# A change to a kernel

A Trainium2 kernel in Tile for eight cores. Each change is traced through the code before it is run; then its result is given, and at the end why.

## The inputs

From the reference program:

~~~python
kernel_name = 'mk_seq_postln_d1_jaxref_r4_96a1fb'
_drawn_inputs = setup_float32
def setup_float32(seed: int=0):
    np.random.seed(seed)
    _w = jnp.asarray
    def _L0_attn_setup():
        import jax, jax.numpy as jnp
        import numpy as np
        B, T, D, H = (4, 512, 256, 16)
        HD = D // H
        NEG = -np.finfo(np.float32).max
        key = jax.random.key(0)
        ks = jax.random.split(key, 9)
        s = 1.0 / np.sqrt(D)
        return {'x': jax.random.normal(ks[0], (B, T, D), jnp.float32), 'wq': jax.random.normal(ks[1], (D, D), jnp.float32) * s, 'bq': jax.random.normal(ks[2], (D,), jnp.float32) * 0.02, 'wk': jax.random.normal(ks[3], (D, D), jnp.float32) * s, 'bk': jax.random.normal(ks[4], (D,), jnp.float32) * 0.02, 'wv': jax.random.normal(ks[5], (D, D), jnp.float32) * s, 'bv': jax.random.normal(ks[6], (D,), jnp.float32) * 0.02, 'wo': jax.random.normal(ks[7], (D, D), jnp.float32) * s, 'bo': jax.random.normal(ks[8], (D,), jnp.float32) * 0.02}
    _L0_attn_in = _L0_attn_setup()
    def _L0_ffn_setup():
        import jax, jax.numpy as jnp
        import numpy as np
        D_MODEL = 256
        D_FF = 1024
        NUM_EXPERTS = 8
        B, N = (16, 256)
        key = jax.random.key(0)
        ks = jax.random.split(key, 7)
        s_in = 1.0 / np.sqrt(D_MODEL)
        s_ff = 1.0 / np.sqrt(D_FF)
        return {'x': jax.random.normal(ks[0], (B, N, D_MODEL), dtype=jnp.float32), 'Wr': jax.random.uniform(ks[1], (D_MODEL, NUM_EXPERTS), jnp.float32, -s_in, s_in), 'br': jax.random.uniform(ks[2], (NUM_EXPERTS,), jnp.float32, -s_in, s_in), 'W1': jax.random.uniform(ks[3], (NUM_EXPERTS, D_MODEL, D_FF), jnp.float32, -s_in, s_in), 'b1': jax.random.uniform(ks[4], (NUM_EXPERTS, D_FF), jnp.float32, -s_in, s_in), 'W2': jax.random.uniform(ks[5], (NUM_EXPERTS, D_FF, D_MODEL), jnp.float32, -s_ff, s_ff), 'b2': jax.random.uniform(ks[6], (NUM_EXPERTS, D_MODEL), jnp.float32, -s_ff, s_ff)}
    _L0_ffn_in = _L0_ffn_setup()
    _d = {'L0_attn_x': _L0_attn_in['x'], 'L0_attn_wq': _L0_attn_in['wq'], 'L0_attn_bq': _L0_attn_in['bq'], 'L0_attn_wk': _L0_attn_in['wk'], 'L0_attn_bk': _L0_attn_in['bk'], 'L0_attn_wv': _L0_attn_in['wv'], 'L0_attn_bv': _L0_attn_in['bv'], 'L0_attn_wo': _L0_attn_in['wo'], 'L0_attn_bo': _L0_attn_in['bo'], 'L0_ffn_Wr': _L0_ffn_in['Wr'], 'L0_ffn_br': _L0_ffn_in['br'], 'L0_ffn_W1': _L0_ffn_in['W1'], 'L0_ffn_b1': _L0_ffn_in['b1'], 'L0_ffn_W2': _L0_ffn_in['W2'], 'L0_ffn_b2': _L0_ffn_in['b2']}
    _x0 = _d['L0_attn_x']
    _d['L0_attn_x'] = jax.random.normal(jax.random.fold_in(jax.random.key(0), 1), (4, 1024, 256), dtype=_x0.dtype)
    del _x0
    return _d
def setup_float32(seed=0):
    import zlib
    import numpy as np
    out = dict(_drawn_inputs(seed))
    spreads = {}
    factors = {'L0_attn_bq': 8.0,
     'L0_attn_bk': 64.0,
     'L0_attn_bo': 2.962,
     'L0_ffn_b1': 4.001,
     'L0_ffn_b2': 3.171,
     'L0_attn_bv': 2.737}
    for name, (base, spread) in spreads.items():
        noise = np.random.default_rng([zlib.crc32(name.encode()), seed]).standard_normal(out[name].shape)
        drawn = base * np.exp(spread * noise) if base else spread * noise
        out[name] = jnp.asarray(drawn.astype(out[name].dtype))
    for name, factor in factors.items():
        out[name] = (out[name] * factor).astype(out[name].dtype)
    return out
def setup_inputs():
    return {k: jnp.asarray(v).astype(jnp.bfloat16) for k, v in setup_float32(0).items()}
~~~

## The kernel

This version passes the check below. Lines that stand in the diff are not repeated here, as marked.

~~~python
import concourse.bass as bass
from concourse import mybir
from concourse.libnrt import get_dma_mask_from_physical, logical_to_physical_core_id, PhysicalAddress
from concourse.masks import make_identity
BF = mybir.dt.bfloat16
F32 = mybir.dt.float32
I32 = mybir.dt.int32
U32 = mybir.dt.uint32
ACT = mybir.ActivationFunctionType
ALU = mybir.AluOpType
ET = mybir.EngineType
EPS = 1e-5
GROUP = [list(range(8))]
def input_shard_spec():
    return {"L0_attn_x": (("core_a", "core_b"), None, None)}
def _route(arm, target):
    rp = logical_to_physical_core_id(target, arm.node_id_4)
    pa = PhysicalAddress.from_phys(rp, arm.node_id_4)
    return pa, get_dma_mask_from_physical(arm.pa.phys, rp)
def kernel(tc, ins, outs):
    nc = tc.nc
    out = outs[0]
    V, S, G, PE = nc.vector, nc.scalar, nc.gpsimd, nc.tensor
    x = ins["L0_attn_x"]
# ... lines 25 to 31 stand in the diff
        wo = sb.tile([128, 2, 256], BF, name="wo")
        brow = sb.tile([6, 128], BF, name="brow")
        b1row = sb.tile([64, 128], BF, name="b1row")
        bo = sb.tile([1, 256], BF, name="bo")
        b2 = sb.tile([1, 8, 256], BF, name="b2")
        br = sb.tile([1, 8], BF, name="br")
        wr = sb.tile([128, 2, 8], BF, name="wr")
# ... lines 39 to 53 stand in the diff
        nc.sync.dma_start(
            out=xo[:].rearrange("p n (o d) -> p n o d", o=1),
            in_=x[0].rearrange("(n p two) d -> p n two d", p=128, two=2)[:, :, bass.ds(par_sp, 1), :])
        nc.sync.dma_start(out=bo[:], in_=ins["L0_attn_bo"].rearrange("(o f) -> o f", o=1))
        nc.sync.dma_start(out=wr[:], in_=ins["L0_ffn_Wr"].rearrange("(k p) f -> p k f", p=128))
        nc.sync.dma_start(out=br[:], in_=ins["L0_ffn_br"].rearrange("(o f) -> o f", o=1))
        nc.sync.dma_start(out=b2[:], in_=ins["L0_ffn_b2"].rearrange("(o e) f -> o e f", o=1))
        nc.sync.dma_start(out=b1row[:], in_=ins["L0_ffn_b1"].rearrange("e (f p) -> (e f) p", p=128))
        for e in range(8):
            nc.sync.dma_start(out=w1[:, e], in_=ins["L0_ffn_W1"][e].rearrange("(k p) f -> p k f", p=128))
            nc.sync.dma_start(out=w2[:, e], in_=ins["L0_ffn_W2"][e].rearrange("(k p) f -> p k f", p=128))
# ... lines 65 to 70 stand in the diff
        qmask = sb.tile([128, 2], F32, name="qmask")
        V.memset(qmask[:], 1.0)
        for a in range(4):
            G.affine_select(out=qmask[32 * a:32 * a + 32, 0:1], in_=qmask[32 * a:32 * a + 32, 0:1], pattern=[[0, 1]],
                            compare_op=ALU.is_ge, fill=0.0, base=15, channel_multiplier=-1)
            G.affine_select(out=qmask[32 * a:32 * a + 32, 1:2], in_=qmask[32 * a:32 * a + 32, 1:2], pattern=[[0, 1]],
                            compare_op=ALU.is_ge, fill=0.0, base=-16, channel_multiplier=1)
        m2 = sb.tile([128, 2, 64], BF, name="m2")
        V.memset(m2[:], 1.0)
        for c in range(2):
            G.affine_select(out=m2[0:64, c], in_=m2[0:64, c], pattern=[[1, 64]], compare_op=ALU.is_ge, fill=0.0,
                            base=0, channel_multiplier=-1)
            G.affine_select(out=m2[64:128, c], in_=m2[64:128, c], pattern=[[1, 64]], compare_op=ALU.is_ge, fill=0.0,
                            base=-(1 - c), channel_multiplier=-1)
        par_g = G.partition_id() % 2
        mask = sb.tile([128, 2, 64], BF, name="mask")
        for r in range(2):
            G.tensor_copy(mask[:, r:r + 1, :], m2[:, bass.ds(par_g, 1), :])
        ones = sb.tile([128, 1], BF, name="ones")
# ... lines 90 to 95 stand in the diff
            pb = sb.tile([128, 2, 2, 1024], BF, name=f"pb{i}")
            V.memset(pb[:, :, :, 0:64], 0.0)
            pbuf.append(pb)
        va = []
        for t in range(4):
# ... lines 101 to 166 stand in the diff
            if t == 0:
                return [[(0, d), (1, d)]]
            if t == 1:
# ... lines 170 to 323 stand in the diff
            cc.wait_inc(cc.sems[4], 1, acquire=[rc[:]])
            tot = sb.tile([1, 8], F32, name="tot")
            V.tensor_add(tot[:], sc[:], rc[:])
            mx = sb.tile([1, 8], F32, name="mx")
            ix = sb.tile([1, 8], U32, name="ix")
            V.max(mx[:], tot[:])
# ... lines 330 to 367 stand in the diff
                        tot_inc = 0
                        for r in range(1, 8):
# ... lines 370 to 383 stand in the diff
~~~

## The check

Each version is built for the chip and then run in the instruction-level simulator with its race detector on. The run must end, and the outputs must be finite and agree with the reference within bounds. A version can fail by a data race, a semaphore race, a deadlock, NaN or inf, wrong values, a read of memory that it has not written, or a refusal by the build. The simulator fills memory that was never written with NaN and refuses most reads of bytes that still belong to an earlier tile. Tile gives a tile its slot at its first write; tiles of one tag take their slots in the order in which the code first writes them, while other ready work may be reordered; a deadlock over slots is found when the kernel is built.

## Change 1, to the kernel above

~~~diff
--- before.py
+++ after.py
@@ -25,7 +25,6 @@
     with tc.sbuf_pool(name="sb", bufs=1) as sb, tc.sbuf_pool(name="wk", bufs=2) as wk, \
             tc.psum_pool(name="ps", bufs=1) as ps:
         xn = sb.tile([128, 8, 256], BF, name="xn")
-        xv = x[0].rearrange("(n p) d -> p n d", p=128)
         wq = sb.tile([128, 2, 256], BF, name="wq")
         wkk = sb.tile([128, 2, 256], BF, name="wkk")
         wv = sb.tile([128, 2, 256], BF, name="wv")
@@ -39,15 +38,17 @@
         xo = sb.tile([128, 4, 256], BF, name="xo")
         w1 = sb.tile([128, 8, 2, 1024], BF, name="w1")
         w2 = sb.tile([128, 8, 8, 256], BF, name="w2")
+        xv = x[0].rearrange("(n p) d -> p n d", p=128)
         def wview(nm):
             return ins[nm].rearrange("(k p) f -> p k f", p=128)
         nc.sync.dma_start(out=xn[:, 0:2], in_=xv[:, 0:2])
         S.dma_start(out=wkk[:], in_=wview("L0_attn_wk"))
         S.dma_start(out=wq[:], in_=wview("L0_attn_wq"))
         for i, nm in enumerate(("L0_attn_bq", "L0_attn_bk", "L0_attn_bv")):
-            nc.sync.dma_start(out=brow[2 * i:2 * i + 2, :], in_=ins[nm].rearrange("(m p) -> m p", p=128))
+            G.dma_start(out=brow[2 * i:2 * i + 2, :], in_=ins[nm].rearrange("(m p) -> m p", p=128))
+        nc.sync.dma_start(out=xn[:, 2:4], in_=xv[:, 2:4])
         nc.sync.dma_start(out=wv[:], in_=wview("L0_attn_wv"))
-        for t in range(1, 4):
+        for t in range(2, 4):
             nc.sync.dma_start(out=xn[:, 2 * t:2 * t + 2], in_=xv[:, 2 * t:2 * t + 2])
         par_sp = nc.sync.partition_id() % 2
         nc.sync.dma_start(out=wo[:], in_=wview("L0_attn_wo"))
@@ -65,6 +66,8 @@
         ident = sb.tile([128, 128], BF, name="ident")
         V.memset(ident[:], 0.0)
         make_identity(nc, ident[:], nomemset=True)
+        wz = sb.tile([128, 512], BF, name="wz")
+        V.memset(wz[:], 0.0)
         warm = sb.tile([1, 1], F32, name="warm")
         V.memset(warm[:], 0.0)
         S.activation(warm[:], warm[:], ACT.Exp)
@@ -90,6 +93,8 @@
         V.memset(ones[:], 1.0)
         onesr = sb.tile([1, 128], BF, name="onesr")
         V.memset(onesr[:], 1.0)
+        epst = sb.tile([128, 1], F32, name="epst")
+        V.memset(epst[:], EPS)
         NP = 4
         pbuf = []
         for i in range(NP):
@@ -101,66 +106,68 @@
             v_ = sb.tile([128, 2, 16, 17], BF, name=f"va{t}")
             V.memset(v_[:, :, :, 16:17], 1.0)
             va.append(v_)
+        rc = sb.tile([1, 8], F32, name="rc")
+        V.memset(rc[:], 0.0)
+        ev_t = [sb.tile([128, 8, 256], BF, name=f"every{t}") for t in range(4)]
+        wrf = sb.tile([128, 2, 8], F32, name="wrf")
+        brh = sb.tile([1, 8], F32, name="brh")
         par_pe = PE.partition_id() % 2
-        mbank = ps.tile([128, 2, 256], F32, name="mbank")
-        mcount = [0]
-        def misc(dt=F32):
-            h = mbank[:, mcount[0] % 2, :]
-            mcount[0] += 1
-            return h if dt == F32 else h.bitcast(BF)
+        def mi(dt=F32):
+            if dt == F32:
+                return ps.tile([128, 512], F32, name="mi", tag="mi", bufs=1)
+            return ps.tile([128, 1024], BF, name="mi", tag="mi", bufs=1)
+        def sct():
+            return ps.tile([128, 2, 512], F32, name="sc", tag="sc", bufs=3)
+        def obank():
+            return ps.tile([128, 512], F32, name="o", tag="o", bufs=1)
         bcol = sb.tile([128, 6], F32, name="bcol")
         xT = [sb.tile([128, 2, 2, 2, 64], BF, name=f"xT{t}") for t in range(4)]
         kT = [sb.tile([128, 2, 256], BF, name=f"kT{t}") for t in range(4)]
         qT = [sb.tile([128, 2, 2, 128], BF, name=f"qT{t}") for t in range(4)]
-        def chunk(t):
-            first = t == 0
-            p = misc(BF)
+        def ch_x(t, p, split=False):
             for kt in range(2):
                 for b in range(2):
-                    PE.transpose(p[:, (kt * 2 + b) * 128:(kt * 2 + b) * 128 + 128],
-                                 xn[:, 2 * t + b, kt * 128:kt * 128 + 128], ident[:])
+                    c = (kt * 2 + b) * 128
+                    PE.transpose(p[:, c:c + 128], xn[:, 2 * t + b, kt * 128:kt * 128 + 128], ident[:])
             for kt in range(2):
                 src = p[:, kt * 256:kt * 256 + 256].rearrange("p (b i two) -> p b two i", b=2, two=2)
-                if first and kt:
+                if split and kt:
                     S.copy(xT[t][:, kt], src)
                 else:
                     V.tensor_copy(xT[t][:, kt], src)
-            if first:
-                bp = misc(BF)
-                PE.transpose(bp[:, 0:6], brow[:], ident[0:6, 0:6])
-                V.tensor_copy(bcol[:], bp[:, 0:6])
-            pq = misc()
+        def ch_q(t, p):
             for m in range(2):
                 for kt in range(2):
-                    PE.matmul(pq[:, m * 128:m * 128 + 128], lhsT=wq[:, kt, m * 128:m * 128 + 128],
+                    PE.matmul(p[:, m * 128:m * 128 + 128], lhsT=wq[:, kt, m * 128:m * 128 + 128],
                               rhs=xT[t][:, kt, :, bass.ds(par_pe, 1), :].rearrange("p b o i -> p b (o i)"),
                               start=kt == 0, stop=kt == 1)
             for m in range(2):
-                for s in range(2):
-                    V.tensor_scalar(qT[t][:, m, s], pq[:, m * 128:m * 128 + 128], scalar1=bcol[:, m:m + 1],
-                                    scalar2=qmask[:, s:s + 1], op0=ALU.add, op1=ALU.mult)
+                V.scalar_tensor_tensor(
+                    qT[t][:, m], p[:, m * 128:m * 128 + 128].unsqueeze(1).to_broadcast([128, 2, 128]), bcol[:, m:m + 1],
+                    qmask[:].unsqueeze(2).to_broadcast([128, 2, 128]), op0=ALU.add, op1=ALU.mult)
+        def ch_k(t, p, act=False):
             for m in range(2):
-                pk = misc()
                 for kt in range(2):
-                    PE.matmul(pk[:, :], lhsT=wkk[:, kt, m * 128:m * 128 + 128],
+                    PE.matmul(p[:, m * 256:m * 256 + 256], lhsT=wkk[:, kt, m * 128:m * 128 + 128],
                               rhs=xT[t][:, kt].rearrange("p b two i -> p (b two i)"), start=kt == 0, stop=kt == 1)
-                if first:
-                    S.activation(kT[t][:, m], pk[:], ACT.Identity, bias=bcol[:, 2 + m:3 + m])
-                else:
-                    V.tensor_scalar(kT[t][:, m], pk[:], scalar1=bcol[:, 2 + m:3 + m], scalar2=None, op0=ALU.add)
+            if act:
+                for m in range(2):
+                    S.activation(kT[t][:, m], p[:, m * 256:m * 256 + 256], ACT.Identity, bias=bcol[:, 2 + m:3 + m])
+            else:
+                V.tensor_tensor(kT[t][:], p[:, 0:512].rearrange("p (m k) -> p m k", m=2),
+                                bcol[:, 2:4].unsqueeze(2).to_broadcast([128, 2, 256]), op=ALU.add)
+        def ch_v(t, p):
             for b in range(2):
-                pv = misc()
                 for kt in range(2):
-                    PE.matmul(pv[:, :], lhsT=xT[t][:, kt, b].rearrange("p two i -> p (two i)"), rhs=wv[:, kt],
-                              start=kt == 0, stop=kt == 1)
-                V.tensor_copy(va[t][:, b, :, 0:16], pv[:].rearrange("p (h d) -> p h d", h=16))
-        def kblk(k, m, rg):
-            return kT[k // 2][32 * rg:32 * rg + 32, m, (k % 2) * 128:(k % 2) * 128 + 128]
+                    PE.matmul(p[:, b * 256:b * 256 + 256], lhsT=xT[t][:, kt, b].rearrange("p two i -> p (two i)"),
+                              rhs=wv[:, kt], start=kt == 0, stop=kt == 1)
+            V.tensor_copy(va[t][:, :, :, 0:16], p[:, 0:512].rearrange("p (b h d) -> p b h d", b=2, h=16))
         def s_piece(dst, t, u, g, s, k):
             m, rg = u // 2, 2 * (u % 2) + g
             rows = slice(32 * rg, 32 * rg + 32)
             q = qT[t][rows, m, s, 64:128] if k == 2 * t + 1 else qT[t][rows, m, s, 0:128]
-            PE.matmul(dst, lhsT=kblk(k, m, rg), rhs=q, start=True, stop=True, tile_position=(32 * rg, 0))
+            PE.matmul(dst, lhsT=kT[k // 2][rows, m, (k % 2) * 128:(k % 2) * 128 + 128], rhs=q, start=True, stop=True,
+                      tile_position=(32 * rg, 0))
         def units(t):
             d = [2 * t + 1, 2 * t]
             rest = list(range(2 * t))
@@ -170,154 +177,213 @@
                 return [[(s, d + rest)] for s in range(2)]
             if t == 2:
                 return [[(0, d), (1, d)], [(0, rest)], [(1, rest)]]
-            return [[(s, d + rest[:2])] for s in range(2)] + [[(s, rest[2:])] for s in range(2)]
+            return [[(0, d + rest[:2])], [(0, rest[2:])], [(1, d + rest[:2])], [(1, rest[2:])]]
         def poff(t, k):
             return 64 if k == 2 * t + 1 else 128 if k == 2 * t else 256 + 128 * k
-        def quad(t, u, pb):
-            for un in units(t):
-                sp = ps.tile([128, 2, 512], F32, name="sc", tag="sc", bufs=3)
-                col = 0
-                segs = []
-                for s, blks in un:
-                    c0 = col
-                    for k in blks:
-                        w = 64 if k == 2 * t + 1 else 128
-                        for g in range(2):
-                            s_piece(sp[:, g, col:col + w], t, u, g, s, k)
-                        col += w
-                    segs.append((s, c0, col - c0, poff(t, blks[0])))
-                if len(segs) == 2:
-                    w, o = segs[0][2], segs[0][3]
-                    S.activation(pb[:, :, :, o:o + w], sp[:, :, 0:2 * w].rearrange("p g (s w) -> p g s w", s=2),
-                                 ACT.Exp, scale=0.25)
-                else:
-                    s, _, w, o = segs[0]
-                    S.activation(pb[:, :, s, o:o + w], sp[:, :, 0:w], ACT.Exp, scale=0.25)
-                if un[0][1][0] == 2 * t + 1:
-                    ss = [s for s, _ in un]
-                    tgt = pb[:, :, ss[0]:ss[-1] + 1, 64:192]
-                    n = len(ss)
-                    V.tensor_tensor(tgt, tgt, mask[:].rearrange("p a b -> p (a b)").unsqueeze(1).unsqueeze(1)
-                                    .to_broadcast([128, 2, n, 128]), op=ALU.mult)
-        def pv(t, u, pb, o):
-            m = u // 2
+        def unit(t, u, pb, un):
+            sp = sct()
+            col = 0
+            segs = []
+            for s, blks in un:
+                c0 = col
+                for k in blks:
+                    w = 64 if k == 2 * t + 1 else 128
+                    for g in range(2):
+                        s_piece(sp[:, g, col:col + w], t, u, g, s, k)
+                    col += w
+                segs.append((s, col - c0, poff(t, blks[0])))
+            s, w, o = segs[0]
+            n = len(segs)
+            if n == 2:
+                S.activation(pb[:, :, :, o:o + w], sp[:, :, 0:2 * w].rearrange("p g (s w) -> p g s w", s=2),
+                             ACT.Exp, scale=0.25)
+            else:
+                S.activation(pb[:, :, s, o:o + w], sp[:, :, 0:w], ACT.Exp, scale=0.25)
+            if un[0][1][0] == 2 * t + 1:
+                tgt = pb[:, :, s:s + n, 64:192]
+                V.tensor_tensor(tgt, tgt, mask[:].rearrange("p a b -> p (a b)").unsqueeze(1).unsqueeze(1)
+                                .to_broadcast([128, 2, n, 128]), op=ALU.mult)
+        def pv(t, u, s, pb, o):
             for g in range(2):
-                for s in range(2):
-                    h = 8 * m + 2 * (2 * (u % 2) + g) + s
-                    blks = [2 * t + 1, 2 * t] + list(range(2 * t))
-                    for i, k in enumerate(blks):
-                        off = 0 if k == 2 * t + 1 else poff(t, k)
-                        PE.matmul(o[:, h, :], lhsT=pb[:, g, s, off:off + 128], rhs=va[k // 2][:, k % 2, h, :],
-                                  start=i == 0, stop=i == len(blks) - 1)
+                h = 8 * (u // 2) + 2 * (2 * (u % 2) + g) + s
+                blks = [2 * t + 1, 2 * t] + list(range(2 * t))
+                for i, k in enumerate(blks):
+                    off = 0 if k == 2 * t + 1 else poff(t, k)
+                    PE.matmul(o[:, h, :], lhsT=pb[:, g, s, off:off + 128], rhs=va[k // 2][:, k % 2, h, :],
+                              start=i == 0, stop=i == len(blks) - 1)
         bop = sb.tile([1, 256], BF, name="bop")
         bvb = sb.tile([128, 2], BF, name="bvb")
         x1 = [sb.tile([128, 256], BF, name=f"x1_{t}") for t in range(4)]
-        x1T = [sb.tile([128, 2, 256], BF, name=f"x1T{t}") for t in range(2)]
+        x1T = sb.tile([128, 2, 512], BF, name="x1T")
         csum = sb.tile([128, 2, 4], F32, name="csum")
-        def rstd_dve(var, tag):
-            ve = wk.tile([128, 1], F32, name="ve", tag="ve" + tag)
+        b1T = sb.tile([128, 64], F32, name="b1T")
+        def rstd_dve(var):
+            nv = wk.tile([128, 1], F32, name="nv")
+            V.tensor_scalar(nv[:], var, scalar1=EPS, scalar2=-0.5, op0=ALU.add, op1=ALU.mult)
+            ve = wk.tile([128, 1], F32, name="ve")
             V.tensor_scalar(ve[:], var, scalar1=EPS, scalar2=None, op0=ALU.add)
-            y = wk.tile([128, 1], F32, name="y", tag="y" + tag)
-            V.tensor_scalar(y[:].bitcast(I32), ve[:].bitcast(I32), scalar1=1, scalar2=None,
-                            op0=ALU.logical_shift_right)
-            V.tensor_scalar(y[:].bitcast(I32), y[:].bitcast(I32), scalar1=-1, scalar2=0x5f3759df,
+            y = wk.tile([128, 1], F32, name="y")
+            V.tensor_scalar(y[:].bitcast(I32), ve[:].bitcast(I32), scalar1=-0.5, scalar2=float(0x5f3759df),
                             op0=ALU.mult, op1=ALU.add)
-            a = wk.tile([128, 1], F32, name="a", tag="a" + tag)
+            a = wk.tile([128, 1], F32, name="a")
             for _ in range(3):
-                V.scalar_tensor_tensor(a[:], y[:], ve[:], y[:], op0=ALU.mult, op1=ALU.mult)
-                V.tensor_scalar(a[:], a[:], scalar1=-0.5, scalar2=1.5, op0=ALU.mult, op1=ALU.add)
-                V.tensor_tensor(y[:], y[:], a[:], op=ALU.mult)
+                V.scalar_tensor_tensor(a[:], y[:], nv[:], y[:], op0=ALU.mult, op1=ALU.mult)
+                V.scalar_tensor_tensor(y[:], a[:], 1.5, y[:], op0=ALU.add, op1=ALU.mult)
             return y
-        def rstd_act(var, tag):
-            sd = wk.tile([128, 1], F32, name="sd", tag="sd" + tag)
+        def rstd_act(var):
+            sd = wk.tile([128, 1], F32, name="sd")
             S.activation(sd[:], var, ACT.Sqrt, bias=epst[:])
-            y = wk.tile([128, 1], F32, name="yy", tag="yy" + tag)
+            y = wk.tile([128, 1], F32, name="yy")
             V.reciprocal(y[:], sd[:])
             return y
-        epst = sb.tile([128, 1], F32, name="epst")
-        V.memset(epst[:], EPS)
-        def layernorm(dst, y_ps, tag, use_act):
-            st = wk.tile([128, 6], F32, name="st", tag="st" + tag)
+        def stats(y_ps):
+            st = wk.tile([128, 6], F32, name="st")
             V.bn_stats(out=st[:], in_=y_ps)
-            mv = wk.tile([128, 2], F32, name="mv", tag="mv" + tag)
+            mv = wk.tile([128, 2], F32, name="mv")
             V.bn_aggr(out=mv[:], in_=st[:])
-            r = rstd_act(mv[:, 1:2], tag) if use_act else rstd_dve(mv[:, 1:2], tag)
-            V.tensor_scalar(dst, y_ps, scalar1=mv[:, 0:1], scalar2=r[:], op0=ALU.subtract, op1=ALU.mult)
-        def post(t, o, last):
-            if t == 0:
-                pbo = misc()
-                V.tensor_copy(bvb[:], bcol[:, 4:6])
-                for kt in range(2):
-                    PE.matmul(pbo[0:1, :], lhsT=bvb[:, kt:kt + 1], rhs=wo[:, kt], start=kt == 0, stop=False)
-                PE.matmul(pbo[0:1, :], lhsT=ones[0:1, :], rhs=bo[:], start=False, stop=True)
-                V.tensor_copy(bop[:], pbo[0:1, :])
-            rec = wk.tile([128, 16], F32, name="rec", tag="rec")
+            return mv
+        def scale_shift(dst, src, mv, r):
+            V.tensor_scalar(dst, src, scalar1=mv[:, 0:1], scalar2=r[:], op0=ALU.subtract, op1=ALU.mult)
+        def p_bo():
+            p = mi()
+            for kt in range(2):
+                PE.matmul(p[0:1, 0:256], lhsT=bvb[:, kt:kt + 1], rhs=wo[:, kt], start=kt == 0, stop=False)
+            PE.matmul(p[0:1, 0:256], lhsT=ones[0:1, :], rhs=bo[:], start=False, stop=True)
+            V.tensor_copy(bop[:], p[0:1, 0:256])
+        def p_b1():
+            p = mi(BF)
+            PE.transpose(p[:, 0:64], b1row[:], ident[0:64, 0:64])
+            V.tensor_copy(b1T[:], p[:, 0:64])
+        at_ = {}
+        def p_norm(t, o):
+            rec = wk.tile([128, 16], F32, name="rec")
             V.reciprocal(rec[:], o[:, :, 16])
-            at = wk.tile([128, 16, 16], BF, name="at", tag="at")
+            at = wk.tile([128, 16, 16], BF, name="at")
             V.tensor_tensor(at[:], o[:, :, 0:16], rec[:].unsqueeze(2).to_broadcast([128, 16, 16]), op=ALU.mult)
-            pt = misc(BF)
-            for kt in range(2):
-                PE.transpose(pt[:, kt * 128:kt * 128 + 128], at[:, 8 * kt:8 * kt + 8, :].rearrange("p h d -> p (h d)"), ident[:])
-            aT = wk.tile([128, 2, 128], BF, name="aT", tag="aT")
-            V.tensor_copy(aT[:].rearrange("p a b -> p (a b)"), pt[:, 0:256])
-            y = misc()
-            PE.matmul(y[:, :], lhsT=ident[:], rhs=xo[:, t], start=True, stop=False)
-            PE.matmul(y[:, :], lhsT=onesr[:], rhs=bop[:], start=False, stop=False)
-            for kt in range(2):
-                PE.matmul(y[:, :], lhsT=aT[:, kt], rhs=wo[:, kt], start=False, stop=kt == 1)
-            layernorm(x1[t][:], y[:], "a", last)
-            pc = misc()
-            for kt in range(2):
-                PE.matmul(pc[:, kt:kt + 1], lhsT=x1[t][:, kt * 128:kt * 128 + 128], rhs=ones[:], start=True, stop=True)
-            V.tensor_copy(csum[:, :, t], pc[:, 0:2])
-            pt2 = misc(BF)
-            for kt in range(2):
-                PE.transpose(pt2[:, kt * 128:kt * 128 + 128], x1[t][:, kt * 128:kt * 128 + 128], ident[:])
-            dst = x1T[t // 2][:, :, (t % 2) * 128:(t % 2) * 128 + 128]
-            src = pt2[:, 0:256].rearrange("p (a b) -> p a b", a=2)
+            at_[t] = at
+        def p_at(t):
+            p = mi(BF)
+            at = at_[t]
+            for kt in range(2):
+                PE.transpose(p[:, kt * 128:kt * 128 + 128], at[:, 8 * kt:8 * kt + 8, :].rearrange("p h d -> p (h d)"),
+                             ident[:])
+            aT = wk.tile([128, 2, 128], BF, name="aT")
+            V.tensor_copy(aT[:].rearrange("p a b -> p (a b)"), p[:, 0:256])
+            at_[t] = aT
+        def p_y(t, last):
+            y = mi()
+            PE.matmul(y[:, 0:256], lhsT=ident[:], rhs=xo[:, t], start=True, stop=False)
+            PE.matmul(y[:, 0:256], lhsT=onesr[:], rhs=bop[:], start=False, stop=False)
+            for kt in range(2):
+                PE.matmul(y[:, 0:256], lhsT=at_[t][:, kt], rhs=wo[:, kt], start=False, stop=kt == 1)
             if last:
-                S.copy(dst, src)
+                mv = stats(y[:, 0:256])
+                scale_shift(x1[t][:], y[:, 0:256], mv, rstd_act(mv[:, 1:2]))
             else:
-                V.tensor_copy(dst, src)
+                ys = wk.tile([128, 256], F32, name="ys")
+                V.tensor_copy(ys[:], y[:, 0:256])
+                mv = stats(ys[:])
+                scale_shift(x1[t][:], ys[:], mv, rstd_dve(mv[:, 1:2]))
+        def p_c(t):
+            p = mi()
+            for kt in range(2):
+                PE.matmul(p[:, kt:kt + 1], lhsT=x1[t][:, kt * 128:kt * 128 + 128], rhs=ones[:], start=True, stop=True)
+            V.tensor_copy(csum[:, :, t], p[:, 0:2])
+        def p_xt(t, last):
+            p = mi(BF)
+            for kt in range(2):
+                PE.transpose(p[:, kt * 128:kt * 128 + 128], x1[t][:, kt * 128:kt * 128 + 128], ident[:])
+            dst = x1T[:, :, t * 128:t * 128 + 128]
+            src = p[:, 0:256].rearrange("p (a b) -> p a b", a=2)
+            (S.copy if last else V.tensor_copy)(dst, src)
         def main(cc):
             cc.wait_entry_barrier(synchronizes=[rc[:]] + [e[:] for e in ev_t])
-            chunk(0)
-            n = 0
-            pend = []
+            with tc.manual_schedule(engines={ET.PE, ET.Activation}):
+                attention()
+            G.tensor_copy(wrf[:], wr[:])
+            G.tensor_scalar(brh[:], br[:], scalar1=0.5, scalar2=None, op0=ALU.mult)
+            router(cc)
+        def attention():
+            wo_ = obank()
+            for _ in range(5):
+                PE.matmul(wo_[:], lhsT=ident[:], rhs=wz[:], start=True, stop=True)
+            A = sct()
+            ch_x(0, A[:, 0].bitcast(BF), split=True)
+            bp = A[:, 1].bitcast(BF)
+            PE.transpose(bp[:, 0:6], brow[:], ident[0:6, 0:6])
+            V.tensor_copy(bcol[:], bp[:, 0:6])
+            B = sct()
+            ch_q(0, B[:, 0])
+            ch_k(0, B[:, 1], act=True)
+            ch_x(1, mi(BF))
+            C = sct()
+            ch_v(0, C[:, 0])
+            ob = obank()
+            ch_k(1, ob)
+            G.tensor_copy(bvb[:], bcol[:, 4:6])
+            fill = [(0, lambda: ch_q(1, mi())), (1, lambda: ch_v(1, mi())), (2, p_bo)]
+            for t, st in ((2, 4), (3, 12)):
+                for j, f in enumerate((lambda p, t=t: ch_x(t, p), lambda p, t=t: ch_q(t, p), lambda p, t=t: ch_k(t, p),
+                                       lambda p, t=t: ch_v(t, p))):
+                    fill.append((st + j, (lambda f=f, j=j: f(mi(BF if j == 0 else F32)))))
+            fill.append((26, p_b1))
+            pvs = []
+            n = q = 0
             for t in range(4):
-                o = ps.tile([128, 16, 17], F32, name="o", tag="o", bufs=1)
+                o = [None]
                 for u in range(4):
-                    pb = pbuf[n % NP]
-                    quad(t, u, pb)
-                    if u == 0 and t < 3:
-                        chunk(t + 1)
-                    pend.append((t, u, pb, o))
-                    if len(pend) > 1:
-                        a = pend.pop(0)
-                        pv(*a)
-                        if a[1] == 3:
-                            post(a[0], a[3], False)
-                    n += 1
-            a = pend.pop(0)
-            pv(*a)
-            sq = sb.tile([1, 1], F32, name="sq")
-            S.activation(sq[:], pbuf[(n - 1) % NP][0:1, 0, 0, 512:513], ACT.Sqrt)
-            post(3, a[3], True)
-            b1T = sb.tile([128, 64], F32, name="b1T")
-            pb1 = misc(BF)
-            PE.transpose(pb1[:, 0:64], b1row[:], ident[0:64, 0:64])
-            V.tensor_copy(b1T[:], pb1[:, 0:64])
-            wrf = sb.tile([128, 2, 8], F32, name="wrf")
-            V.tensor_copy(wrf[:], wr[:])
-            brh = sb.tile([1, 8], F32, name="brh")
-            V.tensor_scalar(brh[:], br[:], scalar1=0.5, scalar2=None, op0=ALU.mult)
+                    pb = pbuf[q % NP]
+                    q += 1
+                    us = units(t)
+                    for i, un in enumerate(us):
+                        unit(t, u, pb, un)
+                        ready = n + 3
+                        if i == len(us) - 1 or (t == 3 and i == 1) or (t == 2 and i == 1):
+                            both = t == 0
+                            for s in ((0, 1) if both else (0,) if i != len(us) - 1 else (1,)):
+                                pvs.append((ready, t, u, s, pb, o))
+                        if t == 1 and i == 0:
+                            pvs.append((ready, t, u, 0, pb, o))
+                        fill.sort(key=lambda z: z[0])
+                        if fill and fill[0][0] <= n:
+                            fill.pop(0)[1]()
+                        while pvs and pvs[0][0] <= n:
+                            run_pv(pvs.pop(0), fill, n)
+                        n += 1
+            while fill:
+                fill.pop(0)[1]()
+            while pvs:
+                run_pv(pvs.pop(0), None, n)
+        def run_pv(item, fill, n):
+            _, t, u, s, pb, o = item
+            if o[0] is None:
+                o[0] = obank()
+            ov = o[0][:, 0:272].rearrange("p (h d) -> p h d", h=16)
+            pv(t, u, s, pb, ov)
+            if u == 3 and s == 1:
+                if t == 3:
+                    sq = sb.tile([1, 1], F32, name="sq")
+                    S.activation(sq[:], pb[0:1, 0, 1, 1023:1024], ACT.Sqrt)
+                p_norm(t, ov)
+                if t < 3:
+                    fill += [(n + 2, lambda: p_at(t)), (n + 3, lambda: p_y(t, False)), (n + 7, lambda: p_c(t)),
+                             (n + 8, lambda: p_xt(t, False))]
+                else:
+                    p_at(3)
+                    p_y(3, True)
+                    p_c(3)
+                    p_xt(3, True)
+        def router(cc):
             rs = sb.tile([128, 2], F32, name="rs")
             V.tensor_reduce(rs[:], csum[:], axis=mybir.AxisListType.X, op=ALU.add)
-            pr = misc()
+            pr = obank()
             for kt in range(2):
                 PE.matmul(pr[0:1, 0:8], lhsT=rs[:, kt:kt + 1], rhs=wrf[:, kt], start=kt == 0, stop=kt == 1)
             sc = sb.tile([1, 8], F32, name="scr")
             V.scalar_tensor_tensor(sc[:], pr[0:1, 0:8], 1.0 / 1024.0, brh[:], op0=ALU.mult, op1=ALU.add)
+            wp = mi()
+            for _ in range(10):
+                PE.matmul(wp[:], lhsT=ident[:], rhs=x1T[:, 0], start=True, stop=True)
             for arm in tc.SwitchCoreId([ET.Pool], n=128):
                 pa, _ = _route(arm, arm.logical ^ 1)
                 cc.remote_dma(rc[:], sc[:], remote_sem=cc.sems[4], pid=pa.pnc, routing_id=pa.rid, dma_engine_mask=0x1)
@@ -330,38 +396,40 @@
             V.max_index(ix[:], mx[:], tot[:])
             ev = nc.values_load(ix[0:1, 0:1], engines=[ET.PE, ET.Activation, ET.DVE], min_val=0, max_val=7,
                                 skip_runtime_bounds_check_because="max_index over eight scores is in 0..7")
-            fin = [sb.tile([128, 256], BF, name=f"fin{t}") for t in range(4)]
+            with tc.manual_schedule(engines={ET.PE, ET.Activation, ET.DVE}):
+                ffn(cc, ev)
+        def ffn(cc, ev):
             b1v = b1T[:].rearrange("p (e f) -> p e f", e=8)
-            for hf in range(2):
-                hT = wk.tile([128, 8, 256], BF, name="hT", tag="hT")
+            hT = [sb.tile([128, 512], BF, name=f"hT{f}") for f in range(8)]
+            for f in range(8):
+                if f % 2 == 0:
+                    ph = sct()
+                for kt in range(2):
+                    PE.matmul(ph[:, f % 2], lhsT=w1[:, bass.ds(ev, 1), kt, f * 128:f * 128 + 128].rearrange("p o f -> p (o f)"),
+                              rhs=x1T[:, kt], start=kt == 0, stop=kt == 1)
+                if f % 2 == 0:
+                    S.activation(hT[f][:], ph[:, f % 2], ACT.Relu, bias=b1v[:, bass.ds(ev, 1), f])
+                else:
+                    V.tensor_scalar(hT[f][:], ph[:, f % 2], scalar1=b1v[:, bass.ds(ev, 1), f], scalar2=0.0,
+                                    op0=ALU.add, op1=ALU.max)
+            ys = [mi()[:, 0:256], obank()[:, 0:256]] + [sct()[:, 0, 0:256] for _ in range(2)]
+            for t in range(4):
+                yy = ys[t]
+                PE.matmul(yy, lhsT=ident[:], rhs=x1[t][:], start=True, stop=False)
+                PE.matmul(yy, lhsT=onesr[:], rhs=b2[:, bass.ds(ev, 1), :].rearrange("p o f -> p (o f)"), start=False, stop=False)
                 for f in range(8):
-                    ph = misc()
-                    for kt in range(2):
-                        PE.matmul(ph[:, :], lhsT=w1[:, bass.ds(ev, 1), kt, f * 128:f * 128 + 128].rearrange("p o f -> p (o f)"),
-                                  rhs=x1T[hf][:, kt], start=kt == 0, stop=kt == 1)
-                    if f % 2:
-                        S.activation(hT[:, f], ph[:], ACT.Relu, bias=b1v[:, bass.ds(ev, 1), f])
-                    else:
-                        V.tensor_scalar(hT[:, f], ph[:], scalar1=b1v[:, bass.ds(ev, 1), f], scalar2=0.0,
-                                        op0=ALU.add, op1=ALU.max)
-                for tt in range(2):
-                    t = 2 * hf + tt
-                    y = ps.tile([128, 2, 512], F32, name="sc", tag="sc", bufs=3)
-                    yy = y[:, 0, 0:256]
-                    PE.matmul(yy, lhsT=ident[:], rhs=x1[t][:], start=True, stop=False)
-                    PE.matmul(yy, lhsT=onesr[:], rhs=b2[:, bass.ds(ev, 1), :].rearrange("p o f -> p (o f)"), start=False, stop=False)
-                    for f in range(8):
-                        PE.matmul(yy, lhsT=hT[:, f, tt * 128:tt * 128 + 128],
-                                  rhs=w2[:, bass.ds(ev, 1), f, :].rearrange("p o f -> p (o f)"), start=False, stop=f == 7)
-                    layernorm(fin[t][:], yy, "b", True)
-            for arm in tc.SwitchCoreId([ET.Pool], n=128):
+                    PE.matmul(yy, lhsT=hT[f][:, t * 128:t * 128 + 128],
+                              rhs=w2[:, bass.ds(ev, 1), f, :].rearrange("p o f -> p (o f)"), start=False, stop=f == 7)
+                mv = stats(yy)
+                scale_shift(ev_t[t][:, 0], yy, mv, rstd_act(mv[:, 1:2]))
+            for arm in tc.SwitchCoreId([ET.Pool, ET.SP], n=128):
                 me = arm.logical % 8
                 root = arm.logical - me
                 for t in range(4):
                     if me:
                         pa, mk = _route(arm, root)
-                        cc.remote_dma(ev_t[t][:, me], fin[t][:], remote_sem=cc.sems[t], pid=pa.pnc, routing_id=pa.rid,
-                                      dma_engine_mask=mk)
+                        cc.remote_dma(ev_t[t][:, me], ev_t[t][:, 0], remote_sem=cc.sems[t], pid=pa.pnc,
+                                      routing_id=pa.rid, dma_engine_mask=mk)
                     else:
                         if t == 0:
                             cc.wait_entry_barrier(synchronizes=[e[:] for e in ev_t])
@@ -370,14 +438,8 @@
                             rp = logical_to_physical_core_id(root + r, arm.node_id_4)
                             tot_inc += bin(get_dma_mask_from_physical(rp, arm.pa.phys)).count("1")
                         cc.wait_inc(cc.sems[t], tot_inc, acquire=[ev_t[t][:]])
-            for t in range(4):
-                V.tensor_copy(ev_t[t][:, 0], fin[t][:])
-                nc.sync.dma_start(out=out[:, 256 * t:256 * t + 256, :].rearrange("b (i two) d -> i b (two d)", two=2),
-                                  in_=ev_t[t][:].rearrange("p (b c) d -> p b (c d)", b=4))
-        rc = sb.tile([1, 8], F32, name="rc")
-        V.memset(rc[:], 0.0)
-        ev_t = [sb.tile([128, 8, 256], BF, name=f"every{t}") for t in range(4)]
-        for t in range(4):
-            G.memset(ev_t[t][:], 0.0)
+                        nc.sync.dma_start(
+                            out=out[:, 256 * t:256 * t + 256, :].rearrange("b (i two) d -> i b (two d)", two=2),
+                            in_=ev_t[t][:].rearrange("p (b c) d -> p b (c d)", b=4))
         with tc.collective(replica_groups=GROUP, shared_outs=[rc[:]] + [e[:] for e in ev_t], sems=5) as cc:
             main(cc)
~~~

### Trace

1. The diff in order.
 - Loads: `xv` moves, `brow` loads move to `G.dma_start`, `xn[:, 2:4]` loads before `wv`, and the loop becomes `range(2, 4)`.
 - `wz` (1 KiB per partition) is added. `epst`, `rc`, `ev_t`, `wrf` and `brh` are created earlier. The `G.memset(ev_t...)` at the end is gone.
 - PSUM: `mbank` is replaced by tag `mi` (1 buf). `sc` keeps 3 bufs of two banks, and `o` becomes a full bank.
 - `chunk` splits into `ch_x/ch_q/ch_k/ch_v`. `quad` and `post` split into `unit`, `pv` per s, and `p_*`.
 - `rstd_dve` is rewritten, and `x1T` becomes one tile.
 - `attention` orders PE and ACT by hand, with lists `fill` and `pvs`. `ffn` does so with DVE too.
 - `fin` is removed. Results go to `ev_t[t][:, 0]`, and only the root issues the output DMA, from `[ET.Pool, ET.SP]`.

2. Loads. `xn` gets 0:2, 2:4, then t=2 gives 4:6 and t=3 gives 6:8, so all eight blocks are covered. `brow` rows 0:2, 2:4 and 4:6 are plain bf16 copies, legal on the Pool queue.

3. PSUM space. `mi` takes 1 bank, `sc` 3 × 2 = 6, and `o` 1, for a total of 8. The bf16 `mi` form is 1024 × 2 = 2048 bytes, the same bank. The space is exactly full and fits.

4. Does any accumulation group lose its bits? The Trainium skill's PSUM page says `first_mm` clears the whole bank on the quadrants written. In `ch_k` both m halves share a bank, but m=0 finishes kt=0,1 before m=1 starts, and clearing touches bits, not data. `ch_q`, `ch_v` and `pv` (each h completes its list of blocks) run the same way. In `p_y` one group covers 256 columns. Closed by the loop nest.

5. Row tiles. `rg = 2 * (u % 2) + g`, and g selects `sp[:, g, ...]`, a separate bank. Two row tiles write one bank only after the slot turned over, which waits for the reads of the tile before: between units, the Exp read. No TensorE pair collides here.

6. Unit layout. At t=0, segments of 192 columns go to pb 64:256. At t=1, 64+128+256 = 448 columns go to 64:512. At t=2 the rest is 512 columns at 256:768. At t=3, 448 columns go to 64:512, then 512 at 512:1024. No piece exceeds one 512-column bank. `pv` reads offset 0:128 for the odd diagonal block, whose first 64 columns are the zero memset of `pb`. The `sq` read at `pb[0:1, 0, 1, 1023:1024]` lies in the last t=3 unit. All are written.

7. Queue run. Units number 4, 8, 12 and 16, so n runs 0-3, 4-11, 12-23, 24-39. At n=0 `ch_q(1)` runs, at n=1 `ch_v(1)`, at n=2 `p_bo`. The t=1 units begin at n=4, with `kT[1]` made beforehand. Chunk 2 runs at n=4..7, before n=12. `p_norm(0)` runs at n=6, adding entries 8, 9, 13 and 14. The stable sort then gives x3 at 12, q3 at 13, `p_c(0)` at 14, k3 at 15, `p_xt(0)` at 16 and v3 at 17, all before n=24. `pv` for t=3 follows later still.

8. Can `run_pv` be called with `fill` as None while t < 3? The last t=2 item is appended at n=23 with ready 26 and runs inside the loop. The last t=3 item is appended at 39 with ready 42, so it runs in the tail, where the `else` branch does not use `fill`. Lambdas bind `t` per call of `run_pv`, and the loop lambdas use `t=t`.

9. Is `pb` overwritten before its `pv`? The tightest case is t=0: pb 0 is written at n=0, its pv runs at n=3, and it is rewritten at n=4. For (0,1), the pv runs at n=4 and the rewrite by t=1, u=1 is at n=6. Later t has more units per u, so the gap widens.

10. Slot cycles under the fixed order. `obank` goes to the warm matmuls, `ob`, then `o` for t=0..3. The first t=1 pv runs at n=7, after `p_norm(0)` at 6. Each `mi` tile is created and drained inside one fill call. `sct` A, B and C have all their readers before the units reuse the slots, and unit n+3 needs only Exp n. In `ffn` four `ph` tiles precede the two `ys` tiles, and `mi`/`o` are last held by `wp` and `pr`, both earlier. Every release stands before the next claim in code order, so that order is itself a schedule without a cycle.

11. Operands. `V.scalar_tensor_tensor` in `ch_q` has one PSUM tensor, a [128,1] scalar and SBUF `qmask`; shapes all become [128,2,128]. `ch_k` has one PSUM input. `G.tensor_copy(bvb, bcol)`, `wrf` and `brh` are all SBUF. `bcol` is written by V before the Pool copy.

12. `rstd_dve`. The integer bits are multiplied by -0.5 and added to the magic number. The skill's VectorE page says the compute is FP32 with integers converted, so rounding near 1e9 is about 64 units, roughly 1e-5 relative. Newton uses a = y·nv·y with nv = -0.5·(var+EPS), then y = (a + 1.5)·y, the right recurrence; three trips suffice.

13. `ev_t` without memset: does anything read unwritten bytes? Non-root cores write `[:, 0]` with `scale_shift` and send just that; their slots 1..7 are never read now that the output DMA stands in the root's branch. The root writes slot 0 itself, and slots 1..7 arrive before `cc.wait_inc(..., acquire=[ev_t[t][:]])`, which precedes the DMA. `rc` keeps its memset. The non-root `out` formerly held zeros in the rows of slots 1..7, so the passing check cannot compare those copies.

14. Could remote writes meet local accesses? Peers write `[:, me]`, me from 1 to 7; V writes `[:, 0]`, disjoint bytes, and `main` still opens with the entry barrier over `ev_t`. Counts per semaphore 0..3 are unchanged, and semaphore 4 still carries `rc`. How the builder places `ev_t` when its first mention is `shared_outs` is not shown; the printed lines give no refusal.

15. Weighing. The riskiest access is the root's full read of `ev_t[t]` without the memset, closed by slot 0's `scale_shift` and the acquiring `cc.wait_inc`. Next is the hand order over one-buffer tags, closed by step 10. No fault was met; the forecast is a pass, with residual doubt over the unseeded shared tiles.

Verdict before the run: it passes the check (chance of passing: 73 in 100).

### Result

The version passed the check.

## Why change 1 passed

A near version read memory that it had not written, or went out of bounds:

~~~text
concourse.bass_interp.WorkerFailure: Worker process crashed during simulation: 2 (exit code 1), 3 (exit code 1), 4 (exit code 1)
Worker 2 raised RuntimeError: Attempt to read data for sbuf tensor every0_207 (id: 38) accessed memory that's partially uninitialized
(The other workers' errors are in this exception's `raised`, and on stderr.)
~~~

From that version to this one:

~~~diff
--- before.py
+++ after.py
@@ -400,5 +400,4 @@
                 ffn(cc, ev)
         def ffn(cc, ev):
-            fin = [sb.tile([128, 256], BF, name=f"fin{t}") for t in range(4)]
             b1v = b1T[:].rearrange("p (e f) -> p e f", e=8)
             hT = [sb.tile([128, 512], BF, name=f"hT{f}") for f in range(8)]
@@ -423,6 +422,6 @@
                               rhs=w2[:, bass.ds(ev, 1), f, :].rearrange("p o f -> p (o f)"), start=False, stop=f == 7)
                 mv = stats(yy)
-                scale_shift(fin[t][:], yy, mv, rstd_act(mv[:, 1:2]))
-            for arm in tc.SwitchCoreId([ET.Pool], n=128):
+                scale_shift(ev_t[t][:, 0], yy, mv, rstd_act(mv[:, 1:2]))
+            for arm in tc.SwitchCoreId([ET.Pool, ET.SP], n=128):
                 me = arm.logical % 8
                 root = arm.logical - me
@@ -430,6 +429,6 @@
                     if me:
                         pa, mk = _route(arm, root)
-                        cc.remote_dma(ev_t[t][:, me], fin[t][:], remote_sem=cc.sems[t], pid=pa.pnc, routing_id=pa.rid,
-                                      dma_engine_mask=mk)
+                        cc.remote_dma(ev_t[t][:, me], ev_t[t][:, 0], remote_sem=cc.sems[t], pid=pa.pnc,
+                                      routing_id=pa.rid, dma_engine_mask=mk)
                     else:
                         if t == 0:
@@ -440,8 +439,7 @@
                             tot_inc += bin(get_dma_mask_from_physical(rp, arm.pa.phys)).count("1")
                         cc.wait_inc(cc.sems[t], tot_inc, acquire=[ev_t[t][:]])
-            for t in range(4):
-                V.tensor_copy(ev_t[t][:, 0], fin[t][:])
-                nc.sync.dma_start(out=out[:, 256 * t:256 * t + 256, :].rearrange("b (i two) d -> i b (two d)", two=2),
-                                  in_=ev_t[t][:].rearrange("p (b c) d -> p b (c d)", b=4))
+                        nc.sync.dma_start(
+                            out=out[:, 256 * t:256 * t + 256, :].rearrange("b (i two) d -> i b (two d)", two=2),
+                            in_=ev_t[t][:].rearrange("p (b c) d -> p b (c d)", b=4))
         with tc.collective(replica_groups=GROUP, shared_outs=[rc[:]] + [e[:] for e in ev_t], sems=5) as cc:
             main(cc)
~~~

The place most likely to break is the output read of `ev_t[t][:]`, because the change removes `G.memset(ev_t[t][:], 0.0)`. After that, a core other than the root writes only slot 0 of each `ev_t[t]`. Slots 1 to 7 are filled only on the root, by `cc.remote_dma(ev_t[t][:, me], ...)`.

The near version kept `in_=ev_t[t][:]` after the join, so every core read all eight slots. Its message names `every0` as "partially uninitialized" on worker 2, with workers 2, 3 and 4 crashed. That fits cores whose slots 1 to 7 nobody writes. The message does not name the instruction, but in that version the sends read `fin[t][:]`, so the output `nc.sync.dma_start` is the only local read of `ev_t`. The deciding rule is the checker's refusal to read unwritten memory, from the stated check and the message.

In this version the output DMA stands in the `else` arm, which runs only where `me` is 0, and `ET.SP` joins the `SwitchCoreId` list. Before the switch, `scale_shift(ev_t[t][:, 0], ...)` writes slot 0 on every core. `cc.wait_inc(cc.sems[t], tot_inc, acquire=[ev_t[t][:]])` makes later reads of that buffer wait for that arm's count, so slots 1 to 7 have arrived. The other cores read only `ev_t[t][:, 0]`, their own layernorm result, as the source of the send.

On a chip. No chip run of this version is shown, and a pass in the simulator leaves that open.

The trace in hindsight. The forecast was right. Step 13 decided it: the unwritten slots, the read moved into the root's arm, and the wait's acquire list.

Step 10: "Each `mi` tile is created and drained inside one fill call" is false. `ch_x(1, mi(BF))` is called directly in `attention`, `p_at(3)` and its followers run from the last `run_pv`, `wp` is written by ten matmuls and never read, and `ys[0]` is made in `ffn` and read there by the layernorm of t=0. The conclusion stands, since the build found no slot cycle.

Step 13 says that slots 1..7 "arrive before `cc.wait_inc(...)`", which is not how the order comes about. The call only declares the count and holds nothing itself; the output DMA, a later read of the buffer in `acquire=`, is what waits for it.

The result settles step 14's open doubt: the shared `ev_t` tiles need no seed here. Step 13's remark that the non-root copies of `out` are not compared is an inference, consistent with the pass.

To carry over. When a zero fill of a gather buffer is removed, list per core which slots get written and make sure that every whole-buffer read runs only on the core that receives them all, after the acquiring wait.
